# A change to a kernel

A Trainium2 kernel in raw Bass. Each change is traced through the code before it is run; then its result is given, and at the end why.

## The inputs

From the reference program:

~~~python
kernel_name = 'mk_flamingo_gated_d1_seqx_r4_db9ae3'
~~~

The reference program's inputs, by name, type and shape:

~~~text
x: float32 [16, 256, 256]
ctx_1024: float32 [16, 77, 256]
fside_Bx16xSxS2_0: float32 [16, 16, 256, 77]
fside_SxS2_0: float32 [256, 77]
mask_BxS2_bf0: bool [16, 77]
g_xattn: float32 [1]
g_ffn: float32 [1]
L0_xattn_Wq: float32 [256, 256]
L0_xattn_bq: float32 [256]
L0_xattn_Wk: float32 [256, 256]
L0_xattn_bk: float32 [256]
L0_xattn_Wv: float32 [256, 256]
L0_xattn_bv: float32 [256]
L0_xattn_Wo: float32 [256, 256]
L0_xattn_bo: float32 [256]
L0_ffn_shared_up: float32 [2, 128, 256]
L0_ffn_shared_down: float32 [2, 256, 128]
L0_ffn_routed_up: float32 [16, 128, 256]
L0_ffn_routed_down: float32 [16, 256, 128]
L0_ffn_router_w: float32 [16, 256]
~~~

## The kernel

This version passes the check below. Parts that the changes do not touch are left out, as marked.

~~~python
from contextlib import ExitStack
from itertools import product
import concourse.bass as bass
from concourse import mybir
F32 = mybir.dt.float32
U8 = mybir.dt.uint8
U32 = mybir.dt.uint32
I32 = mybir.dt.int32
ALU = mybir.AluOpType
ACT = mybir.ActivationFunctionType
X = mybir.AxisListType.X
B, T, E = 16, 256, 256
H, D, S = 16, 16, 77
N_SHARED, N_ROUTED, TOP_K, HID = 2, 16, 4, 128
# ... lines 15 to 17 left out
P = 128
TOK = 512
G = B * T // TOK
TILES = TOK // P
BPG = TOK // T
C = E // P
HPC = H // C
QN = 4
RG = P // QN
QH = H // QN
QW = QH * S
KB_W = 2 * S
ROW_GROUPS = 4
RS = 3
HEADS = [HPC * c + 2 * g + h for g in range(QN) for c in range(C) for h in range(2)]
HALF = HPC * S
HCH = -(-HALF // P)
HSP = HCH * P
# ... lines 36 to 42 stand in the diff
DUMMY = [N_ROUTED * c for c in CAP]
BLOCKS = [((b - a) * TOK * TOP_K + N_ROUTED * (P - 1)) // P for a, b in SEGS]
PAIRS = [-(-n // 2) for n in BLOCKS]
FIRST_PAIR = [sum(PAIRS[:s]) for s in range(len(SEGS))]
NPAIR = sum(PAIRS)
SEG_PAIR = [s for s in range(len(SEGS)) for _ in range(PAIRS[s])]
MAXJ = max(b - a for a, b in SEGS) * TILES
ROW = 258
YROWS = TOP_K + 1
LIST_STEP = 8
PAD_PARTS = 4
XG, YR, CR = 10, 5, 4
# ... lines 55 to 58 left out
VB = 2
V_PIECES = []
for _h in range(HPC):
    _r = _h * S
    while _r < (_h + 1) * S:
        _k = _r // P
        _n = min((_h + 1) * S, (_k + 1) * P) - _r
        V_PIECES.append((_h, _r - _h * S, _n, _k, _r % P))
        _r += _n
ROUTER_STEPS = 24
# ... lines 69 to 261 stand in the diff
    pairs = [(q,) for q in range(NPAIR)]
    if step == "DOWN" and engine != "PE":
        return [(q,) for (q,) in pairs if q % 2 == TAKES_Y[engine]]
    if step in ("RIN", "TURN", "STAGE", "UP", "DOWN", "SPREAD"):
        return pairs
    if step == "DU":
        return [(e,) for e in range(N_ROUTED)]
    if step == "DW":
        return list(product(range(N_ROUTED), range(BPG)))
# ... lines 271 to 292 left out
    for step, idx in ORDER["PE"]:
# ... lines 294 to 309 left out
def block_program(nc, x, ctxT, mask, attn_mask, g_x, g_f, wkvT, wqoT, bqk, bo, bv, wffn, wr, ident_c, tri_c, const_c,
                  ones_c, pad, out):
    with ExitStack() as es:
        def sb(name, shape, dt=F32):
            return es.enter_context(nc.sbuf_tensor(name, shape, dt))
        def sem(name):
            return es.enter_context(nc.semaphore(name))
        def sems(name, k):
            return [sem(f"{name}{i}") for i in range(k)]
# ... lines 319 to 340 left out
        xrow = sb("xrow", [P, 2, TILES, TOP_K, ROW])
# ... lines 342 to 404 left out
        bank_full, bank_free = sems("bank_full", NBANK), sems("bank_free", NBANK)
        bias_in, bv_in, am_in, ident_in, consts_in, ctx_in, kv_in, qo_in, small_in, ctx_rest_in, rt_in = (sem(s) for s in (
            "bias_in", "bv_in", "am_in", "ident_in", "consts_in", "ctx_in", "kv_in", "qo_in", "small_in", "ctx_rest_in",
            "rt_in"))
        ws_in, wr_in = sem("ws_in"), sem("wr_in")
        k_stored, ones_in = sems("k_stored", len(KW)), sem("ones_in")
        v_stored = sems("v_stored", VB)
        k_zeroed, v_zeroed, rows_zeroed, half_made = (sem(s) for s in (
            "k_zeroed", "v_zeroed", "rows_zeroed", "half_made"))
        tan_done, tbo_done = sem("tan_done"), sem("tbo_done")
        x_loaded, mask_loaded, mask_neg, mask_ready = (sem(s) for s in (
            "x_loaded", "mask_loaded", "mask_neg", "mask_ready"))
        ln_stats, ln_aggr = sems("ln_stats", 2), sems("ln_aggr", 2)
        ln_var, ln_rstd = sems("ln_var", 2), sems("ln_rstd", 2)
# ... lines 419 to 426 stand in the diff
        xg_in, y_out = sems("xg_in", XG), sems("y_out", XG)
        staged, y_act, y_dve = sem("staged"), sem("y_act"), sem("y_dve")
        x1_stored = sems("x1_stored", 2)
        c_in, c_out = sems("c_in", CR), sems("c_out", CR)
        c_part, c_sum = sem("c_part"), sem("c_sum")
        gated, out_stored = sem("gated"), sem("out_stored")
# ... lines 433 to 435 left out
        mask_v = mask.rearrange("(g b) s -> g (b s)", b=BPG)
        def bc_mid(ap, k):
            return ap.unsqueeze(1).to_broadcast([ap.shape[0], k, ap.shape[1]])
# ... lines 439 to 462 left out
        def _(sp):
# ... lines 464 to 482 left out
            def key_blocks(b):
                r = b % 2
                if b < 2:
                    sp.wait_ge(k_zeroed, 1)
                    for m in range(C):
                        wait_free(sp, ("K", (0, m)))
                else:
                    wait_full(sp, ("S", ((b - 2) // BPG, 2 * (b % BPG) + 1, QN - 1)))
# ... lines 491 to 493 left out
                for h8 in range(HPC):
                    rows = slice(D * h8, D * h8 + D)
# ... lines 496 to 500 left out
                    sp.dma_start(k_blk[rows, r, :, S * h:S * h + S], src).then_inc(kblk_loaded[r], 16)
            def value_blocks(b):
# ... lines 503 to 505 left out
                else:
                    wait_full(sp, ("PV", ((b - 2) // BPG, 2 * (b % BPG) + 1)))
                sp.wait_ge(v_stored[i % VB], 16 * (i // VB + 1))
                v_b = v_scr[i][:, j * E:(j + 1) * E].rearrange("s (c d) -> s c d", c=C)
                for h8, s0, rows, k, p0 in V_PIECES:
                    sp.dma_start(v_blk[p0:p0 + rows, r, :, k, D * h8:D * h8 + D],
                                 v_b[s0:s0 + rows, :, D * h8:D * h8 + D]).then_inc(vblk_loaded[r], 16)
            def load_experts(part):
                if part == 0:
                    sp.dma_start(w_ffn[:, 0:N_SHARED, :].rearrange("p a n -> p (a n)"), wffn[:, 0:N_SHARED * 512])\
                        .then_inc(ws_in, 16)
# ... lines 517 to 522 stand in the diff
                    wait_free(sp, ("W", (n, j)))
                sp.dma_start(x1_v[s][n - SEGS[s][0]][:, :, TOP_K, :], x_res[:, n % 2, :, :]).then_inc(x1_stored[n % 2], 16)
            def store_table(s):
# ... lines 526 to 541 left out
            def rows_in(q):
                s, r = SEG_PAIR[q], q % XG
                if q == FIRST_PAIR[s]:
                    sp.wait_ge(tab_in, 16 * (s + 1))
                    sp.wait_ge(pads_out, 16 * (len(SEGS) + N_ROUTED * (s + 1)))
                    for k in range(2):
                        sp.wait_ge(rows_out[k], 16 * TILES * TOP_K * len(range(k, SEGS[s][1], 2)))
# ... lines 549 to 599 left out
            for step, idx in ORDER["SP"]:
# ... lines 601 to 612 left out
                elif step == "MASKIN" and idx[0]:
                    load_mask(*idx)
                elif step == "KOUT":
                    store_keys(*idx)
                elif step == "VOUT":
                    store_values(*idx)
                elif step == "KB":
                    key_blocks(*idx)
                elif step == "VB":
# ... lines 622 to 627 stand in the diff
                    store_table(*idx)
                elif step == "PADS":
                    pad_lists(*idx)
                elif step == "TABLE":
                    load_table(*idx)
                elif step == "RIN":
                    rows_in(*idx)
                elif step == "FETCH":
# ... lines 636 to 644 left out
        def _(act):
# ... lines 646 to 655 left out
            def take_xt(n, c):
                u = ("XT", (n, c))
                wait_full(act, u)
                nc.scalar.activation(xq_t[:, c, :], bank(u)[:, :], ACT.Copy).then_inc(bank_free[BANK[u]], 1)
# ... lines 660 to 664 left out
            def exps(n, t, c):
                act.wait_ge(max_done, 2 * (TILES * n + t) + c + 1)
                r = (TILES * n + t) % RS
                for h in range(HPC):
                    s = scr[:, r, c, S * h:S * h + S]
                    last = nc.scalar.activation(s, s, ACT.Exp, bias=nmx[:, r, HPC * c + h:HPC * c + h + 1])
                last.then_inc(exp_done, 1)
            def take_pt(n, t, i):
                u = ("PT", (n, t, i))
                k = min(4, NCH - 4 * i)
                wait_full(act, u)
                nc.scalar.activation(p_t[:, t % 2, 4 * i:4 * i + k, :].rearrange("p k n -> p (k n)"),
                                     bank(u)[:, 0:k * P], ACT.Copy).then_inc(bank_free[BANK[u]], 1)
            def take_ot(n, j):
                u = ("OT", (n, j))
# ... lines 680 to 691 stand in the diff
                nc.scalar.activation(x2_t[:, :, T * j:T * j + T], bank(u)[:, :].rearrange("p (c n) -> p c n", c=C),
                                     ACT.Copy).then_inc(bank_free[BANK[u]], 1)
            def router_exp(n):
                act.wait_ge(r_shifted, n + 1)
                nc.scalar.activation(r_exp[:, :, :], r_exp[:, :, :], ACT.Exp).then_inc(r_exped, 1)
            def take_u(n, i):
                u = ("U", (n, i))
# ... lines 699 to 704 left out
            def take_turned(q):
                u = ("TURN", (q,))
                wait_full(act, u)
                nc.scalar.activation(x_t[:, q % 2, :], bank(u)[:, :], ACT.Copy).then_inc(bank_free[BANK[u]], 1)
# ... lines 709 to 712 left out
            def take_y(q):
# ... lines 714 to 717 left out
                for b in range(2):
                    last = nc.scalar.activation(y_sb[:, q % YR, b, :], bank(u)[:, b * E:(b + 1) * E], ACT.Copy,
                                                scale=xg[:, q % XG, b, E + 1:E + 2])
                last.then_inc(bank_free[BANK[u]], 1)
            act.wait_ge(bias_in, 16)
            for step, idx in ORDER["ACT"]:
# ... lines 724 to 727 left out
                elif step == "Q":
# ... lines 729 to 732 left out
                elif step == "EXP":
                    exps(*idx)
                elif step == "PT":
# ... lines 736 to 743 stand in the diff
                    router_exp(*idx)
                elif step == "U":
                    take_u(*idx)
                elif step == "DU":
                    gelu_all(*idx)
                elif step == "TURN":
                    take_turned(*idx)
                elif step == "UP":
# ... lines 752 to 755 left out
        def _(dve):
# ... lines 757 to 759 left out
            def take_v(i):
# ... lines 761 to 763 left out
                if i >= VB:
                    dve.wait_ge(v_stored[i % VB], 16 * (i // VB))
                wait_full(dve, u)
                nc.vector.tensor_tensor(v_st[0:S, i % VB, :].rearrange("p (j n) -> p j n", j=2),
                                        bank(u)[0:S, :].rearrange("p (j n) -> p j n", j=2),
                                        bc_mid(bv_b[0:S, :], 2), ALU.add).then_inc(bank_free[BANK[u]], 1)
# ... lines 770 to 838 left out
            def residual(n, j):
                u = ("O", (n, j))
                rows = x_res[:, n % 2, 2 * j:2 * j + 2, :]
# ... lines 842 to 866 left out
            def pick_experts(n):
# ... lines 868 to 905 left out
                rows = xrow[:, n % 2, :, :, :].rearrange("p t k w -> p (t k) w")
# ... lines 907 to 993 left out
            def shared_out(n, j):
                u = ("W", (n, j))
                rows = x_res[:, n % 2, 2 * j:2 * j + 2, :]
# ... lines 997 to 1000 left out
            def gated_out(e, j):
# ... lines 1002 to 1006 left out
                for t in (2 * j, 2 * j + 1):
                    rows = x_res[:, (G - 1) % 2, t, :]
                    last = nc.vector.scalar_tensor_tensor(out=rows, in0=bank(u)[:, (t % 2) * E:(t % 2 + 1) * E],
# ... lines 1010 to 1012 left out
            def stage(q):
# ... lines 1014 to 1021 left out
                for b in range(2):
                    e = experts[2 * ((q - FIRST_PAIR[s]) % LIST_STEP) + b]
                    last = nc.vector.tensor_copy(w_up[:, q % 2, b, :],
                                                 w_ffn[:, bass.ds(e, 1), 0:2 * P].rearrange("p a n -> p (a n)"))
                last.then_inc(staged, 1)
            def take_y(q):
# ... lines 1028 to 1031 left out
                for b in range(2):
                    last = nc.vector.tensor_scalar(y_sb[:, q % YR, b, :], bank(u)[:, b * E:(b + 1) * E],
# ... lines 1034 to 1046 left out
            for step, idx in ORDER["DVE"]:
# ... lines 1048 to 1085 left out
                elif step == "SUM":
                    add_up(*idx)
        @block.gpsimd
        def _(pool):
            bound = nc.gpsimd.alloc_register("bound")
            def root(k, done, t0, t1):
                pool.wait_ge(ln_var[k], done)
                nc.gpsimd.tensor_tensor(rstd[:, k, t0:t1], ve[:, k, t0:t1], neg_half[:, t0:t1], ALU.pow)\
                    .then_inc(ln_rstd[k], 1)
# ... lines 1095 to 1101 stand in the diff
                        xrow[:, n % 2, t, k, :], None).then_inc(rows_out[n % 2], 16)
            def spread(q):
                s, u = SEG_PAIR[q], ("DOWN", (q,))
# ... lines 1105 to 1113 left out
            nc.gpsimd.memset(xrow[:, :, :, :, E:ROW], 0.0).then_inc(rows_zeroed, 1)
# ... lines 1115 to 1126 left out
        def _(pe):
# ... lines 1128 to 1173 left out
            def scores(n, t, i):
# ... lines 1175 to 1183 left out
                for c in range(C):
                    for g in groups:
                        u, rows = ("S", (n, t, g)), slice(RG * g, RG * g + RG)
# ... lines 1187 to 1372 left out
def kernel(x, ctx_1024, fside_Bx16xSxS2_0, fside_SxS2_0, mask_BxS2_bf0, g_xattn, g_ffn, L0_xattn_Wq, L0_xattn_bq,
# ... lines 1374 to 1389 left out
    rows = [np.arange(N_ROUTED)] + [np.arange(N_ROUTED) * cap for cap in CAP] + [np.arange(MAXJ) * P]
# ... lines 1391 to 1421 left out
~~~

## The check

Each version is built for the chip and then run in the instruction-level simulator with its race detector on. The run must end, and the outputs must be finite and agree with the reference within bounds. A version can fail by a data race, a semaphore race, a deadlock, NaN or inf, wrong values, a read of memory that it has not written, or a refusal by the build. The simulator fills memory that was never written with NaN and refuses most reads of bytes that still belong to an earlier tile.

## Change 1, to the kernel above

~~~diff
--- before.py
+++ after.py
@@ -36,7 +36,7 @@
 NCH = C * HCH
 VW = P + HPC
 CTX = B * S
-SEGS = ((0, 5), (5, 7))
+SEGS = ((0, 4), (4, 7))
 ROUTED = SEGS[-1][1]
 SEG_OF = [s for s, (a, b) in enumerate(SEGS) for _ in range(a, b)]
 CAP = [(b - a) * TOK + P for a, b in SEGS]
@@ -69,193 +69,193 @@
 TABLE_STEPS = 18
 DUE = {
     "PE": {
-        "K": (859, 999, 2180, 2394, 3655, 5281,),
-        "V": (1139, 1414, 1933, 2534, 3416, 3891, 5774, 5947,),
-        "XT": (1312, 1356, 3328, 3372, 6164, 6208, 12049, 12093, 16148, 16192, 20024, 20068, 23900, 23944, 30456,
-            31597,),
-        "Q": (1587, 1760, 4534, 4751, 8956, 9129, 12962, 13179, 17091, 17482, 20967, 21358, 24843, 25234, 32490,
-            33125,),
-        "S": (2106, 2125, 2143, 2162, 2320, 2339, 2357, 2376, 2707, 2726, 2744, 2763, 5207, 5226, 5244, 5263, 5700,
-            5719, 5737, 5756, 6418, 6437, 6455, 6474, 7067, 7086, 7104, 7123, 7776, 7795, 7813, 7832, 10082, 10101,
-            10119, 10138, 10434, 10453, 10471, 10490, 10764, 10783, 10801, 10820, 11354, 11373, 11391, 11410, 14172,
-            14191, 14209, 14228, 14716, 14735, 14753, 14772, 15021, 15040, 15058, 15077, 15547, 15566, 15584, 15603,
-            18048, 18067, 18085, 18104, 18592, 18611, 18629, 18648, 18897, 18916, 18934, 18953, 19423, 19442, 19460,
-            19479, 21924, 21943, 21961, 21980, 22468, 22487, 22505, 22524, 22773, 22792, 22810, 22829, 23299, 23318,
-            23336, 23355, 26041, 26060, 26078, 26097, 26350, 26369, 26387, 26406, 26604, 26623, 26641, 26660, 27196,
-            27215, 27233, 27252, 34479, 34498, 34516, 34535, 37173, 37192, 37210, 37229, 39278, 39297, 39315, 39334,
-            39568, 39587, 39605, 39624,),
-        "PT": (3084, 3128, 3172, 3272, 3589, 3633, 5097, 5141, 5185, 6120, 6256, 6300, 6727, 6897, 6941, 7591, 7635,
-            7679, 7701, 8129, 8173, 9972, 10016, 10060, 11011, 11055, 11099, 11242, 11663, 11707, 11888, 13698,
-            13915, 13937, 14025, 14069, 14790, 14946, 14990, 15503, 15621, 15665, 16350, 17655, 17916, 17938, 17982,
-            18026, 18666, 18822, 18866, 19379, 19497, 19541, 20226, 21531, 21792, 21814, 21858, 21902, 22542, 22698,
-            22742, 23255, 23373, 23417, 24102, 25407, 25668, 25690, 25734, 25778, 26851, 26895, 26939, 27084, 27505,
-            27549, 27703, 28721, 28765, 28787, 29062, 34457, 35420, 36649, 36693, 39524, 39914, 40973, 42276, 42507,
-            42897, 43704, 44526, 44570,),
-        "PV": (4064, 4299, 5421, 6492, 7356, 7850, 9737, 10199, 11428, 12510, 14246, 14481, 15268, 15792, 18122,
-            18357, 19144, 19668, 21998, 22233, 23020, 23544, 25806, 26115, 27270, 28269, 33760, 35185, 38409, 41678,
-            43381, 44752,),
-        "OT": (4707, 6853, 8211, 10593, 13135, 14898, 16236, 18774, 20112, 22650, 23988, 26487, 30412, 35556, 42096,
-            45174,),
-        "O": (4924, 7183, 8439, 10838, 13352, 15095, 16574, 18971, 20450, 22847, 24326, 26678, 30962, 35780, 42551,
-            45357,),
-        "X2": (5656, 8085, 9347, 11932, 13981, 16027, 17699, 19903, 21575, 23779, 25451, 27592, 32446, 36422, 43337,
-            46077,),
-        "R": (8259, 12158, 16394, 20270, 24146, 27917, 36721, 46943,),
-        "RK": (9302, 12917, 17264, 21140, 25016, 28676, 37593,),
-        "U": (8612, 8784, 12338, 12745, 16747, 16919, 20623, 20795, 24499, 24671, 28097, 28504, 38644, 39352, 47395,
-            48219,),
-        "W": (9391, 9564, 13525, 13742, 17309, 17743, 21185, 21619, 25061, 25495, 29417, 31641, 40995, 42724, 48853,
-            49658,),
-        "DU": (50293, 52196, 53841, 54014, 54535, 54708, 55229, 55402, 55923, 56096, 56617, 56790, 57311, 57484,
-            58005, 58178,),
-        "DW": (50928, 51477, 52736, 53380, 54187, 54274, 54361, 54448, 54881, 54968, 55055, 55142, 55575, 55662,
-            55749, 55836, 56269, 56356, 56443, 56530, 56963, 57050, 57137, 57224, 57657, 57744, 57831, 57918, 58351,
-            58438, 58525, 58612,),
-        "TURN": (28892, 29015, 29290, 29334, 30324, 30368, 30874, 30918, 31509, 31553, 32358, 32402, 33037, 33081,
-            33672, 33716, 34369, 34413, 35097, 35141, 35692, 35736, 36561, 36605, 37085, 37129, 37638, 38039, 38365,
-            39190, 39234, 39826, 39870, 40389, 40885, 40929, 41260, 41913, 41957, 42232, 42919, 43616, 43660, 44482,
-            44592, 45218, 45622, 45666, 45897, 46033, 46855, 46899, 47307, 47351, 48131, 48175, 48765, 48809, 49570,
-            49614, 50205, 50249, 50840, 50884, 51389, 51433, 52108, 52152, 52648, 52692, 53292, 53336,),
-        "UP": (29106, 29198, 29950, 30042, 30500, 30592, 31135, 31227, 31814, 31906, 32663, 32755, 33298, 33390,
-            33995, 34087, 34553, 34645, 35464, 35600, 36143, 36235, 36901, 36993, 37501, 37947, 38083, 38816, 38908,
-            39642, 39734, 40205, 40297, 40793, 41168, 41494, 41586, 42140, 42415, 43153, 43245, 44108, 44200, 44660,
-            45082, 45530, 45805, 45941, 46311, 46403, 47123, 47215, 47757, 47849, 48391, 48483, 49026, 49118, 49831,
-            49923, 50466, 50558, 51015, 51107, 51564, 51656, 52369, 52461, 52918, 53010, 53467, 53559,),
-        "DOWN": (29590, 29855, 30134, 30229, 30684, 30779, 31319, 31414, 31998, 32263, 32847, 32942, 33482, 33577,
-            34179, 34274, 34737, 35002, 35953, 36048, 36327, 36466, 37311, 37406, 37682, 38175, 38270, 39000, 39095,
-            40015, 40110, 40433, 40528, 41304, 41399, 42001, 42320, 42963, 43058, 43748, 43843, 44292, 44387, 44987,
-            45262, 45710, 46121, 46216, 46495, 46760, 47567, 47662, 47941, 48036, 48575, 48670, 49210, 49475, 50015,
-            50110, 50650, 50745, 51199, 51294, 51748, 52013, 52553, 52823, 53102, 53197, 53651, 53746,),
+        "K": (859, 999, 1933, 2147, 2534, 3734,),
+        "V": (1139, 1414, 2361, 3383, 3874, 5264, 5790, 6007,),
+        "XT": (1312, 1356, 3295, 3339, 6246, 6290, 11601, 11645, 16290, 16334, 20118, 20162, 26617, 26661, 31257,
+            31577,),
+        "Q": (1587, 1760, 4517, 4734, 7355, 7572, 12086, 12483, 16661, 16878, 20806, 21152, 26980, 27153, 33197,
+            33682,),
+        "S": (2073, 2092, 2110, 2129, 2287, 2306, 2324, 2343, 2674, 2693, 2711, 2730, 5190, 5209, 5227, 5246, 5716,
+            5735, 5753, 5772, 7046, 7065, 7083, 7102, 7969, 7988, 8006, 8025, 8771, 8790, 8808, 8827, 9235, 9254,
+            9272, 9291, 9922, 9941, 9959, 9978, 10479, 10498, 10516, 10535, 11733, 11752, 11770, 11789, 14019, 14038,
+            14056, 14075, 14328, 14347, 14365, 14384, 14701, 14720, 14738, 14757, 15291, 15310, 15328, 15347, 18201,
+            18220, 18238, 18257, 18510, 18529, 18547, 18566, 18887, 18906, 18924, 18943, 19477, 19496, 19514, 19533,
+            21563, 21582, 21600, 21619, 22284, 22303, 22321, 22340, 22668, 22687, 22705, 22724, 23407, 23426, 23444,
+            23463, 28744, 28763, 28781, 28800, 29321, 29340, 29358, 29377, 32528, 32547, 32565, 32584, 34463, 34482,
+            34500, 34519, 36057, 36076, 36094, 36113, 36685, 36704, 36722, 36741, 37306, 37325, 37343, 37362, 39460,
+            39479, 39497, 39516,),
+        "PT": (3051, 3095, 3139, 3239, 3556, 3600, 5080, 5124, 5168, 5963, 6180, 6224, 6586, 6767, 6811, 7925, 8215,
+            8259, 9338, 9596, 9640, 9860, 10231, 10275, 10423, 10832, 10876, 11036, 11362, 11579, 11689, 12829,
+            12873, 13563, 13607, 13997, 14948, 14992, 15036, 15179, 15600, 15644, 15825, 16378, 16422, 17631, 17675,
+            17763, 19134, 19178, 19222, 19365, 19830, 20096, 20629, 20673, 21325, 21519, 22218, 22262, 22624, 22821,
+            22865, 23319, 23481, 23525, 23732, 24253, 24297, 26016, 28505, 28722, 29484, 30049, 30093, 31213, 32102,
+            32506, 33638, 33855, 33899, 35220, 35529, 35709, 37262, 37413, 37457, 38640, 38729, 38773, 40022, 40613,
+            40701, 40767, 42269, 42313,),
+        "PV": (4047, 4282, 5437, 6351, 7120, 8536, 9996, 10553, 11127, 11807, 13112, 14093, 15365, 16055, 17224,
+            18275, 19551, 20394, 21637, 22389, 23084, 24018, 24491, 28862, 30890, 32690, 34629, 36131, 38177, 39225,
+            41436, 42474,),
+        "OT": (4690, 6707, 9018, 11080, 12439, 14454, 16834, 18640, 20762, 22777, 24815, 29277, 33109, 36553, 39798,
+            42896,),
+        "O": (4907, 6873, 9388, 11406, 12656, 14775, 17051, 18961, 20979, 22911, 25583, 29528, 33370, 36824, 40066,
+            43079,),
+        "X2": (5672, 7528, 10788, 12042, 13519, 15685, 17719, 19786, 23363, 23680, 26573, 30292, 34324, 37571, 42038,
+            43928,),
+        "R": (7745, 12259, 15875, 19916, 23838, 30523, 37902, 44468,),
+        "RK": (8491, 13067, 16616, 20717, 24770, 31488, 38684,),
+        "U": (8043, 8281, 12895, 13347, 16444, 17459, 20222, 21347, 24319, 25844, 31621, 34152, 39053, 39534, 44923,
+            45652,),
+        "W": (8845, 9062, 13651, 13824, 17855, 18028, 21872, 22045, 27788, 28549, 35047, 35264, 40811, 43663, 46286,
+            47091,),
+        "DU": (47726, 50319, 52225, 53588, 54217, 54390, 54911, 55084, 55605, 55778, 56299, 56472, 56993, 57166,
+            57687, 57860,),
+        "DW": (49054, 49957, 50818, 51136, 52765, 53270, 53948, 54130, 54563, 54650, 54737, 54824, 55257, 55344,
+            55431, 55518, 55951, 56038, 56125, 56212, 56645, 56732, 56819, 56906, 57339, 57426, 57513, 57600, 58033,
+            58120, 58207, 58294,),
+        "TURN": (24726, 24859, 24995, 25756, 25800, 26339, 26797, 26841, 27700, 27744, 28818, 29189, 29233, 29888,
+            31125, 31169, 31533, 32602, 32646, 33153, 33921, 34959, 35003, 35573, 35731, 36597, 36641, 37707, 37751,
+            38596, 38795, 39934, 39978, 40657, 40723, 41763, 41902, 42430, 42940, 43344, 43388, 43619, 43972, 44835,
+            44879, 45564, 45608, 46198, 46242, 47003, 47047, 47638, 47682, 48178, 48409, 48453, 48966, 49010, 49590,
+            49634, 50044, 50275, 50774, 51092, 51410, 51454, 52137, 52181, 52677, 52721, 53226, 53544,),
+        "UP": (24903, 25039, 25491, 26155, 26247, 26705, 27326, 27418, 27961, 28053, 29097, 29796, 30431, 30798,
+            31396, 31918, 32010, 32925, 33017, 34060, 34537, 35437, 35617, 35965, 36461, 37479, 37615, 38412, 38504,
+            39706, 39842, 40429, 40521, 41344, 41671, 41946, 42177, 42804, 43252, 43527, 43836, 44376, 44743, 45190,
+            45282, 45824, 45916, 46459, 46551, 47264, 47356, 47899, 47991, 48317, 48592, 48684, 49141, 49233, 49773,
+            49865, 50183, 50682, 51000, 51318, 51593, 51685, 52398, 52490, 52947, 53039, 53452, 53856,),
+        "DOWN": (25131, 25396, 26060, 26383, 26478, 26885, 27510, 27605, 28145, 28410, 29701, 30336, 30703, 31301,
+            31823, 32146, 32241, 33543, 33965, 34368, 34864, 35775, 35870, 36366, 36997, 37807, 38082, 38863, 38958,
+            40239, 40334, 40984, 41079, 41807, 42082, 42335, 42709, 42984, 43432, 44016, 44111, 44648, 45095, 45374,
+            45469, 46008, 46103, 46643, 46738, 47448, 47543, 48083, 48222, 48497, 48776, 48871, 49325, 49678, 50088,
+            50492, 50587, 50905, 51223, 51498, 51777, 52042, 52582, 52852, 53131, 53357, 53761, 54035,),
     },
     "ACT": {
-        "K": (1027, 1167, 4226, 4286, 4845, 5449,),
-        "XT": (1384, 1434, 3918, 4176, 6304, 8251, 12185, 12443, 16404, 16662, 20280, 20538, 24156, 24414, 30560,
-            31695,),
-        "Q": (1788, 1961, 4735, 4952, 9182, 9472, 13331, 13391, 17580, 17895, 21456, 21771, 25332, 25647, 32710,
-            33326,),
-        "EXP": (2456, 2792, 3000, 3355, 3619, 3968, 5832, 6040, 6445, 6653, 6917, 7266, 7474, 7829, 8498, 8726,
-            10432, 10818, 11026, 11381, 11672, 12235, 12757, 13451, 14522, 14730, 15138, 15346, 16096, 16454, 16788,
-            17244, 18398, 18606, 19014, 19222, 19808, 20330, 20664, 21120, 22274, 22482, 22890, 23098, 23684, 24206,
-            24540, 24996, 26402, 26660, 26868, 27223, 27487, 28000, 28284, 28680, 34945, 35480, 39096, 39631, 40555,
-            41390, 42133, 43073,),
-        "PT": (3208, 3264, 3320, 3563, 3827, 3883, 5169, 5225, 5281, 6248, 6354, 6410, 6861, 7175, 7231, 7682, 7738,
-            7794, 8351, 8407, 8463, 10044, 10100, 10156, 11234, 11290, 11346, 11589, 11880, 12150, 12493, 13787,
-            14164, 14199, 14255, 14311, 14938, 15044, 15100, 15575, 15693, 15749, 16732, 17955, 18011, 18046, 18102,
-            18158, 18814, 18920, 18976, 19451, 19569, 19625, 20608, 21831, 21887, 21922, 21978, 22034, 22690, 22796,
-            22852, 23327, 23445, 23501, 24484, 25707, 25763, 25798, 25854, 25910, 27076, 27132, 27188, 27431, 27909,
-            27965, 28228, 29073, 29186, 29603, 29659, 34555, 36060, 36827, 36883, 40161, 40217, 41090, 42661, 42717,
-            42981, 43866, 44652, 44708,),
-        "OT": (4795, 7125, 8301, 10768, 13281, 14994, 16354, 18870, 20230, 22746, 24106, 26610, 30510, 35688, 42469,
-            45246,),
-        "COPY": (5618, 8037, 9258, 11936, 13950, 15932, 17681, 20016, 21557, 23892, 25433, 27695, 32382, 36414,),
-        "X2": (5782, 8201, 9422, 12100, 14114, 16304, 17845, 20180, 21721, 24056, 25597, 27859, 32660, 36663, 43409,
-            46162,),
-        "REXP": (8706, 12549, 16712, 20588, 24464, 28208, 36987, 47209,),
-        "U": (8934, 9122, 12569, 13093, 16996, 17184, 20872, 21060, 24748, 24936, 28492, 29221, 38844, 40398, 47679,
-            48419,),
-        "DU": (50494, 52397, 54042, 54215, 54736, 54909, 55430, 55603, 56124, 56297, 56818, 56991, 57512, 57685,
-            58206, 58379,),
-        "TURN": (29016, 29129, 29489, 29546, 30396, 30453, 30946, 31003, 31581, 31638, 32546, 32603, 33109, 33166,
-            33744, 33801, 34441, 34498, 35366, 35423, 35946, 36003, 36713, 36770, 37343, 37400, 37710, 38111, 38478,
-            39517, 39574, 40047, 40104, 40498, 40976, 41033, 41333, 42019, 42076, 42604, 43016, 43752, 43809, 44595,
-            44743, 45296, 45694, 45751, 45969, 46105, 46927, 46984, 47565, 47622, 48203, 48260, 48837, 48894, 49642,
-            49699, 50277, 50334, 50912, 50969, 51461, 51518, 52180, 52237, 52761, 52818, 53364, 53421,),
-        "UP": (29409, 29449, 30070, 30162, 30620, 30712, 31255, 31347, 31934, 32026, 32783, 32875, 33418, 33510,
-            34115, 34207, 34673, 34765, 35738, 35906, 36263, 36355, 37135, 37303, 37621, 38067, 38203, 38936, 39028,
-            39839, 40007, 40358, 40458, 41125, 41293, 41811, 41979, 42773, 42941, 43544, 43712, 44228, 44320, 44800,
-            45202, 45650, 45925, 46061, 46431, 46523, 47357, 47525, 47877, 47969, 48511, 48603, 49146, 49238, 49951,
-            50043, 50586, 50678, 51135, 51227, 51684, 51776, 52489, 52581, 53038, 53130, 53587, 53679,),
-        "DOWN": (29883, 30257, 30807, 31442, 32291, 32970, 33605, 34302, 35281, 36116, 36578, 37457, 37975, 38393,
-            39432, 40273, 40891, 41726, 42519, 43459, 44136, 44510, 45385, 46244, 46788, 47739, 48064, 48698, 49503,
-            50138, 50773, 51322, 52041, 52676, 53225, 53774,),
+        "K": (1027, 1167, 4193, 4253, 4828, 4888,),
+        "XT": (1384, 1434, 3885, 4143, 6956, 7006, 11732, 11990, 16484, 16534, 20359, 20617, 26736, 26786, 32110,
+            32256,),
+        "Q": (1788, 1961, 4718, 4948, 7556, 8173, 12452, 12790, 16863, 17309, 21017, 21473, 27181, 27354, 33993,
+            34234,),
+        "EXP": (2423, 2759, 2967, 3322, 3586, 3935, 5679, 5937, 6343, 6551, 7681, 7889, 8994, 9380, 9644, 9943,
+            10207, 10506, 10770, 11119, 11433, 11782, 12244, 12582, 14369, 14755, 14963, 15318, 15609, 16014, 16276,
+            16973, 18555, 18941, 19149, 19504, 20096, 20409, 21137, 21756, 22381, 22589, 22994, 23202, 23516, 23865,
+            24129, 25533, 29094, 29705, 30645, 31311, 32878, 33432, 34826, 35304, 36430, 36984, 37981, 38479, 39241,
+            39577, 40333, 41167,),
+        "PT": (3175, 3231, 3287, 3530, 3794, 3850, 5152, 5208, 5264, 6145, 6252, 6308, 6759, 6865, 6921, 8117, 8431,
+            8487, 9588, 9852, 9908, 10151, 10415, 10471, 10714, 11028, 11084, 11377, 11641, 11697, 12040, 12901,
+            12957, 13657, 13713, 14047, 15171, 15227, 15283, 15526, 15867, 15923, 15958, 16584, 16640, 17897, 17953,
+            18009, 19357, 19413, 19469, 19712, 19908, 20324, 20905, 20961, 21533, 22092, 22290, 22346, 22797, 22903,
+            22959, 23410, 23724, 23830, 24073, 24357, 24413, 26336, 28577, 28772, 30351, 30457, 30610, 31929, 32200,
+            32619, 34053, 34294, 34350, 35777, 35833, 35946, 37519, 37575, 37889, 38952, 39008, 39064, 40217, 40962,
+            41075, 41756, 42341, 42397,),
+        "OT": (4778, 6815, 9330, 11327, 12512, 14705, 16923, 18891, 20855, 22853, 24887, 29430, 33214, 36766, 39973,
+            42968,),
+        "X2": (5887, 7616, 10978, 12114, 13607, 15817, 17847, 19858, 23466, 23780, 26686, 30407, 34442, 37799, 42110,
+            44000,),
+        "REXP": (8097, 12562, 16222, 20304, 24337, 30981, 38317, 44734,),
+        "U": (8243, 8522, 13095, 13547, 16675, 17659, 20667, 21568, 24519, 26151, 32306, 34492, 39785, 40273, 45164,
+            45852,),
+        "DU": (47927, 50520, 52426, 53789, 54418, 54591, 55112, 55285, 55806, 55979, 56500, 56673, 57194, 57367,
+            57888, 58061,),
+        "TURN": (24798, 24937, 25067, 26037, 26094, 26432, 26876, 26933, 27772, 27829, 28890, 29648, 30294, 30513,
+            31254, 31815, 31872, 32674, 32731, 33936, 34385, 35247, 35512, 35889, 35981, 37405, 37462, 37924, 38422,
+            38895, 39184, 40103, 40160, 41018, 41110, 41852, 41974, 42502, 43018, 43416, 43473, 43691, 44050, 45050,
+            45107, 45677, 45734, 46311, 46368, 47116, 47173, 47751, 47808, 48250, 48481, 48538, 49038, 49095, 49703,
+            49760, 50116, 50347, 50846, 51164, 51482, 51539, 52209, 52266, 52790, 52847, 53339, 53616,),
+        "UP": (25023, 25159, 25869, 26296, 26392, 26836, 27446, 27538, 28081, 28173, 29480, 30126, 30570, 31086,
+            31647, 32070, 32160, 33264, 33768, 34194, 34657, 35569, 35737, 36123, 36816, 37631, 37849, 38687, 38855,
+            40023, 40063, 40754, 40922, 41588, 41812, 42066, 42297, 42924, 43372, 43647, 43956, 44496, 44882, 45310,
+            45402, 45944, 46036, 46579, 46671, 47384, 47476, 48019, 48111, 48437, 48712, 48804, 49261, 49353, 49893,
+            49985, 50303, 50802, 51120, 51438, 51713, 51805, 52518, 52610, 53067, 53159, 53572, 53976,),
+        "DOWN": (25424, 26211, 26601, 27633, 28438, 30041, 31001, 31985, 32534, 34109, 35162, 36038, 37320, 38337,
+            39099, 40669, 41503, 42205, 42832, 43555, 44404, 45224, 45592, 46226, 47031, 47666, 48345, 48899, 49618,
+            50211, 50710, 51346, 52070, 52705, 53254, 53884,),
     },
     "DVE": {
-        "V": (1340, 1615, 3491, 3560, 4647, 4831, 6921, 6990,),
-        "LN1": (530, 2840, 5012, 11352, 15653, 19529, 23405, 29112,),
-        "LN1B": (831, 3158, 5988, 11901, 16000, 19876, 23752, 29696,),
-        "MASK": (1118, 5888, 8279, 12357, 16667, 20543, 24419, 27992,),
-        "ROWS": (1418, 3629, 10585, 14675, 18551, 22427, 27862, 32473,),
-        "S": (2208, 2249, 2290, 2331, 2524, 2565, 2606, 2647, 3035, 3076, 3117, 3298, 5411, 5452, 5493, 5610, 6128,
-            6169, 6210, 6251, 6520, 6561, 6602, 6643, 7169, 7210, 7251, 7292, 7878, 7919, 7960, 8001, 10184, 10225,
-            10266, 10307, 10715, 10756, 10797, 10838, 11031, 11150, 11311, 11547, 12041, 12082, 12123, 12164, 14274,
-            14315, 14356, 14397, 14890, 14931, 14972, 15013, 15206, 15247, 15288, 15407, 16301, 16342, 16383, 16424,
-            18150, 18191, 18232, 18273, 18766, 18807, 18848, 18889, 19082, 19123, 19164, 19283, 20177, 20218, 20259,
-            20300, 22026, 22067, 22108, 22149, 22642, 22683, 22724, 22765, 22958, 22999, 23040, 23159, 24053, 24094,
-            24135, 24176, 26154, 26195, 26236, 26277, 26555, 26596, 26637, 26678, 26871, 26990, 27151, 27192, 27385,
-            27426, 27467, 27669, 34581, 34622, 34663, 34762, 38647, 38746, 38787, 38828, 39380, 39421, 39462, 39503,
-            39696, 39737, 39836, 40105,),
-        "MAX": (2372, 2448, 2688, 2764, 3339, 3415, 5651, 5812, 6292, 6368, 6684, 6845, 7333, 7487, 8042, 8203,
-            10348, 10424, 10879, 10955, 11588, 11664, 12205, 12281, 14438, 14599, 15054, 15130, 15924, 16225, 16465,
-            16541, 18314, 18475, 18930, 19006, 19724, 20101, 20341, 20417, 22190, 22351, 22806, 22882, 23600, 23977,
-            24217, 24293, 26318, 26479, 26719, 26795, 27233, 27309, 27710, 27786, 34861, 34937, 39012, 39233, 39544,
-            39620, 40233, 40309,),
-        "PV": (4327, 4562, 5727, 6760, 7683, 8118, 10000, 10500, 11740, 12907, 14514, 14805, 15568, 16140, 18390,
-            18681, 19444, 20016, 22266, 22557, 23320, 23892, 26069, 26394, 27584, 29365, 34023, 35448, 38869, 41941,
-            43644, 45015,),
-        "O": (5207, 7409, 8640, 11072, 13553, 15329, 17097, 19205, 20973, 23081, 24849, 26912, 31163, 35981, 42763,
-            45558,),
-        "LN2": (5291, 7563, 8724, 11191, 13637, 15448, 17181, 19324, 21057, 23200, 24933, 27031, 31247, 36065, 42847,
-            45642,),
-        "LN2B": (5534, 7789, 9174, 11825, 13866, 15848, 17597, 19800, 21473, 23676, 25349, 27508, 32298, 36330,
-            43236, 45920,),
-        "R": (8467, 12457, 16617, 20493, 24369, 28125, 36929, 47151,),
-        "GATE": (8844, 12577, 16767, 20643, 24519, 28236, 37249, 47393,),
-        "IDX": (9375, 12992, 17337, 21213, 25089, 28794, 37724,),
-        "W": (9635, 9765, 13757, 13943, 17673, 17944, 21549, 21820, 25885, 25963, 29618, 31842, 41196, 42967, 49054,
-            49859,),
-        "DW": (51043, 51769, 52851, 53495, 54302, 54390, 54478, 54566, 54996, 55084, 55172, 55260, 55690, 55778,
-            55866, 55954, 56507, 56595, 56683, 56771, 57174, 57262, 57350, 57438, 57836, 57924, 58012, 58100, 58498,
-            58586, 58674, 58762,),
-        "TABLE": (25425, 38042,),
-        "STAGE": (28566, 29054, 29307, 29450, 30070, 30162, 30620, 30712, 31367, 31682, 31934, 32026, 32783, 32875,
-            33418, 33510, 34115, 34349, 34704, 34803, 35584, 35720, 36272, 36406, 37021, 37666, 37984, 38589, 38688,
-            38954, 39088, 39778, 39877, 40385, 40449, 40913, 41288, 41614, 41706, 42260, 42535, 43312, 43376, 44228,
-            44320, 44780, 45202, 45762, 45996, 46230, 46431, 46523, 47243, 47335, 47965, 48265, 48633, 48948, 49146,
-            49238, 50092, 50156, 50663, 50727, 51135, 51369, 51711, 51857, 52530, 52594, 53038, 53130,),
-        "DOWN": (29978, 30352, 30902, 31595, 32386, 33065, 33700, 34407, 35125, 36185, 36589, 37579, 38502, 39146,
-            40146, 40556, 41427, 42124, 43086, 43871, 44415, 45110, 45833, 46339, 46883, 47878, 48178, 48861, 49617,
-            50233, 50868, 51427, 52136, 52946, 53320, 53894,),
-        "SUM": (47723, 48023, 48323, 48478, 49462, 49937, 50320, 50508, 51556, 51965, 52375, 52694, 53739, 54056,
-            54654, 54809, 55348, 55512, 56042, 56197, 56352, 56859, 57019, 57526, 57681, 58188, 58343, 58850,),
+        "V": (1340, 1615, 3458, 3657, 4776, 6388, 7749, 7818,),
+        "LN1": (530, 2807, 4956, 10755, 15248, 19434, 25196, 30013,),
+        "LN1B": (831, 3125, 5932, 11117, 15762, 19746, 26394, 30546,),
+        "MASK": (1118, 5832, 9534, 12312, 17019, 21863, 25670, 35037,),
+        "ROWS": (1418, 3527, 10148, 14522, 18708, 23672, 29247, 36052,),
+        "S": (2175, 2216, 2257, 2298, 2491, 2532, 2573, 2614, 3002, 3043, 3084, 3265, 5355, 5396, 5437, 5554, 6072,
+            6113, 6154, 6195, 7152, 7313, 7354, 7395, 8071, 8112, 8483, 8524, 9062, 9103, 9144, 9185, 9712, 9873,
+            9914, 9955, 10363, 10404, 10445, 10562, 11035, 11076, 11257, 11298, 11835, 11876, 11993, 12034, 14121,
+            14162, 14203, 14244, 14652, 14693, 14734, 14775, 14968, 15087, 15443, 15484, 15978, 16019, 16060, 16151,
+            18307, 18348, 18389, 18430, 18838, 18879, 18920, 18961, 19154, 19273, 19705, 19971, 20214, 20255, 20296,
+            20752, 22048, 22089, 22130, 22171, 22520, 22561, 22602, 22643, 22921, 22962, 23003, 23044, 23802, 23843,
+            23884, 23925, 28846, 28887, 28928, 28969, 29435, 29476, 29517, 29558, 32630, 32671, 32712, 32753, 34578,
+            34619, 34660, 34701, 36182, 36223, 36264, 36305, 36792, 36833, 36874, 36915, 37408, 37525, 37566, 37665,
+            39768, 39809, 39908, 39949,),
+        "MAX": (2339, 2415, 2655, 2731, 3306, 3382, 5595, 5671, 6236, 6312, 7597, 7673, 8910, 8986, 9226, 9302, 9996,
+            10072, 10603, 10679, 11339, 11500, 12160, 12236, 14285, 14446, 14816, 14892, 15525, 15902, 16192, 16683,
+            18471, 18632, 19002, 19078, 20012, 20088, 21053, 21667, 22212, 22288, 22769, 22845, 23085, 23520, 23966,
+            25449, 29010, 29086, 29599, 29675, 32794, 32870, 34742, 34818, 36346, 36594, 36956, 37110, 37706, 37840,
+            40218, 40637,),
+        "PV": (4310, 4545, 5747, 6614, 7512, 8825, 10278, 10950, 11415, 12075, 13476, 14361, 15677, 16598, 17487,
+            18547, 19886, 20667, 21963, 22684, 23435, 24708, 24793, 29162, 31339, 32953, 34894, 36422, 38675, 39625,
+            41699, 42737,),
+        "O": (5151, 7074, 9634, 11607, 12920, 15009, 17252, 19195, 21589, 23161, 25784, 29751, 33571, 37032, 40294,
+            43280,),
+        "LN2": (5235, 7193, 9753, 11691, 13004, 15128, 17336, 19314, 21743, 23315, 25868, 29835, 33655, 37186, 40459,
+            43364,),
+        "LN2B": (5478, 7436, 10486, 11917, 13400, 15601, 17633, 19629, 23239, 23596, 26260, 30208, 33888, 37449,
+            41920, 43788,),
+        "R": (7953, 12467, 16101, 20164, 24270, 30744, 38110, 44676,),
+        "GATE": (8153, 12590, 16268, 20337, 24378, 31009, 38345, 44921,),
+        "IDX": (8565, 13140, 16759, 20793, 24878, 31744, 38760,),
+        "W": (9378, 9456, 13852, 14025, 18056, 18229, 22364, 22442, 27989, 28750, 35248, 35465, 41012, 43864, 46488,
+            47292,),
+        "DW": (49169, 50101, 50933, 51348, 52880, 53385, 54063, 54245, 54678, 54766, 54854, 54942, 55480, 55568,
+            55656, 55744, 56142, 56230, 56318, 56406, 56804, 56892, 56980, 57068, 57466, 57554, 57642, 57730, 58148,
+            58236, 58324, 58412,),
+        "TABLE": (21129, 39107,),
+        "STAGE": (24042, 24320, 25138, 25391, 25612, 26336, 26621, 26825, 27446, 27680, 28081, 28173, 29377, 29955,
+            30686, 30918, 31516, 32038, 32130, 33045, 33137, 34180, 34979, 35557, 35737, 36670, 36734, 37607, 37782,
+            39567, 39710, 39850, 39990, 40579, 40713, 41464, 41791, 42083, 42297, 42924, 43484, 43718, 43956, 44496,
+            44863, 45406, 45470, 45947, 46260, 46579, 46671, 47384, 47718, 48019, 48319, 48437, 48712, 48946, 49412,
+            49476, 50043, 50189, 50303, 50802, 51120, 51438, 51713, 51805, 52518, 52610, 53067, 53159,),
+        "DOWN": (25525, 26534, 27008, 27738, 28533, 30459, 31424, 32269, 33775, 34491, 35965, 36507, 37930, 39020,
+            40372, 41107, 41996, 42458, 43107, 44139, 44771, 45528, 46173, 46766, 47631, 48232, 48620, 49004, 49801,
+            50615, 51028, 51621, 52165, 52975, 53480, 54158,),
+        "SUM": (45251, 45615, 45792, 46018, 47066, 47476, 47795, 48077, 49257, 49534, 49888, 50391, 51990, 52252,
+            52668, 53219, 55099, 55325, 55832, 55987, 56494, 56649, 57156, 57311, 57818, 57973, 58500, 58655,),
     },
     "POOL": {
-        "RT1": (733, 3043, 5215, 11765, 15856, 19732, 23608, 29570,),
-        "RT2": (5419, 7691, 8852, 11675, 13768, 15576, 17309, 19637, 21185, 23513, 25061, 27389, 32200, 36193, 43138,
-            45770,),
-        "SCAT": (9643, 10151, 10659, 11167, 13260, 13858, 14366, 14874, 17605, 18113, 18621, 19129, 21481, 21989,
-            22497, 23005, 25357, 25865, 26373, 26881, 29062, 29660, 32290, 34322, 38058, 39328, 40344, 41360,),
-        "SPREAD": (30168, 30422, 30676, 30930, 31184, 31438, 31692, 31946, 32798, 33052, 33306, 33560, 33814, 34068,
-            34830, 35084, 35338, 35592, 36283, 36537, 36791, 37045, 37550, 37804, 38566, 38820, 39074, 39836, 40090,
-            40852, 41106, 41868, 42122, 42376, 42630, 42884, 43228, 43482, 43736, 43990, 44244, 44510, 44764, 45205,
-            45478, 45928, 46337, 46591, 46881, 47135, 47832, 48086, 48340, 48594, 48848, 49102, 49596, 49850, 50231,
-            50485, 50866, 51120, 51415, 51669, 52134, 52388, 52769, 53041, 53318, 53572, 53867, 54121,),
+        "RT1": (733, 3010, 5159, 10958, 15530, 19637, 26252, 30388,),
+        "RT2": (5363, 7321, 10357, 11819, 13132, 15440, 17535, 19442, 23093, 23443, 26162, 29963, 33790, 37314,
+            41822, 43690,),
+        "SCAT": (8833, 9341, 9849, 10447, 13408, 13916, 14424, 14932, 17027, 17625, 18133, 18641, 21061, 21569,
+            22077, 22585, 25146, 26596, 27358, 28374, 32012, 33028, 34134, 34896, 39028, 39536, 40298, 41060,),
+        "SPREAD": (25654, 25908, 26342, 27104, 27866, 28120, 28882, 29136, 29390, 29644, 30134, 30554, 31094, 31519,
+            32520, 32774, 33536, 33880, 34642, 35404, 35658, 36060, 36314, 36602, 37413, 38025, 38430, 40044, 40806,
+            41568, 41912, 42166, 42420, 42674, 42928, 43182, 43436, 43780, 44034, 44288, 44542, 44866, 45317, 45623,
+            45877, 46268, 46522, 46861, 47124, 47726, 47980, 48327, 48581, 48835, 49089, 49343, 49711, 49965, 50304,
+            50710, 50964, 51218, 51472, 51726, 52163, 52417, 52798, 53070, 53347, 53601, 53977, 54253,),
     },
     "SP": {
-        "XIN": (151, 2360, 4500, 10966, 15248, 19124, 23000, 28077,),
+        "XIN": (151, 2360, 4458, 10360, 14860, 19042, 24462, 29629,),
         "L_1": (2780,),
         "L_S": (4542,),
         "W_IN": (3200, 4878,),
-        "KOUT": (1772, 4416, 5802,),
-        "VOUT": (2318, 2402, 4374, 4458, 5760, 5844, 7360, 7402,),
-        "KB": (1268, 1814, 2444, 5424, 6520, 7878, 11008, 11456, 15290, 15649, 19166, 19525, 23042, 23401, 28119,
-            30303,),
-        "VB": (3366, 3870, 4920, 6856, 8214, 10462, 12773, 14744, 16055, 18620, 19931, 22496, 23807, 27489, 29799,
-            35622,),
-        "X1": (9851, 14029, 18030, 21906, 27447, 31961, 43153,),
-        "MASKIN": (0, 1226, 5996, 8718, 12465, 16775, 20651, 24527,),
-        "OUT": (58770, 58858,),
-        "TABLE1": (25893, 38510,),
-        "TABLE": (27993, 40266,),
-        "PADS": (25935, 26313, 26691, 27069, 38552, 38930, 39308, 39686,),
-        "RIN": (28455, 28724, 28825, 28926, 29026, 29127, 29228, 29329, 29430, 29698, 30639, 30844, 31098, 31352,
-            31606, 31860, 32114, 32383, 33220, 33474, 33728, 33982, 34236, 34490, 35252, 35521, 36126, 36227, 36705,
-            36959, 37213, 37467, 37972, 38241, 40064, 40165, 40350, 40451, 40551, 41274, 41528, 42290, 42544, 42798,
-            43052, 43306, 43650, 43904, 44158, 44427, 44666, 44932, 45186, 45627, 45900, 46350, 46759, 47028, 47303,
-            47643, 48598, 48741, 48884, 49026, 49553, 50056, 50713, 50855, 51056, 51198, 51761, 52170,),
-        "FETCH": (47129, 47171, 47213, 47255, 48842, 48984, 49127, 49169, 50813, 50963, 51156, 51299, 52918, 53056,
-            53376, 53511, 54859, 54958, 55058, 55556, 55827, 56098, 56595, 56640, 56756, 57514, 57559, 58207,),
-        "STORE": (47886, 48186, 48486, 48699, 49822, 50156, 50483, 50671, 51719, 52128, 52538, 52857, 53902, 54219,
-            54817, 55000, 55511, 55675, 56205, 56360, 56515, 57022, 57182, 57689, 57844, 58351, 58506, 59013,),
+        "KOUT": (1772, 4374, 5844,),
+        "VOUT": (2318, 2402, 4416, 4500, 5886, 6465, 7826, 7895,),
+        "KB": (1268, 1814, 2444, 5424, 7148, 9303, 10024, 11835, 14902, 15393, 19084, 19579, 24705, 26318, 30142,
+            34565,),
+        "VB": (3366, 3870, 4920, 6614, 8799, 10816, 12255, 14356, 16318, 18538, 20657, 23235, 25713, 29125, 33211,
+            36394,),
+        "COPY": (5760, 7520, 10570, 12171, 13484, 15729, 17717, 19915, 23823, 23907, 26654, 30478, 34059, 37533,),
+        "X1": (9639, 14111, 18315, 23193, 28836, 35551, 43959,),
+        "MASKIN": (0, 1226, 5940, 9681, 12759, 17127, 23151, 26940,),
+        "OUT": (58420, 58508,),
+        "TABLE1": (21597, 39575,),
+        "TABLE": (23739, 41331,),
+        "PADS": (21639, 22017, 22395, 22773, 39617, 39995, 40373, 40751,),
+        "RIN": (23991, 24260, 24361, 24504, 24604, 25041, 25142, 25243, 25344, 25612, 26217, 26738, 26839, 27536,
+            28288, 28542, 29671, 29940, 30041, 30562, 30662, 31037, 31516, 31941, 32942, 33715, 33958, 34302, 35064,
+            35826, 36080, 36898, 36999, 37268, 37835, 38447, 38852, 41129, 41230, 41990, 42334, 42603, 42842, 43096,
+            43350, 43604, 43858, 44202, 44456, 44725, 44994, 45340, 46223, 46431, 46573, 46840, 47271, 48205, 48305,
+            48569, 48712, 48981, 49662, 50093, 50481, 50750, 50851, 50952, 51179, 51349, 51719, 52399,),
+        "FETCH": (44826, 44868, 44910, 44952, 46338, 46531, 46674, 46716, 48448, 48490, 48670, 49082, 51095, 51137,
+            51279, 51819, 54675, 54717, 54759, 54801, 55820, 55865, 56513, 56559, 57207, 57252, 57900, 57945,),
+        "STORE": (45441, 45778, 45955, 46181, 47229, 47639, 47958, 48406, 49420, 49763, 50051, 51053, 52153, 52500,
+            52831, 53382, 55262, 55488, 55995, 56150, 56657, 56812, 57319, 57474, 57987, 58136, 58663, 58818,),
     },
 }
 def indices(engine, step):
@@ -419,8 +419,9 @@
         xn_ready, row_ready, xr_ready = sem("xn_ready"), sem("row_ready"), sem("xr_ready")
         kblk_loaded, vblk_loaded = sems("kblk_loaded", 2), sems("vblk_loaded", 2)
         max_done, exp_done, rden_done = sem("max_done"), sem("exp_done"), sem("rden_done")
-        router, r_shifted, r_exped, selected, slots_ready, copied = (sem(s) for s in (
-            "router", "r_shifted", "r_exped", "selected", "slots_ready", "copied"))
+        router, r_shifted, r_exped, selected, slots_ready = (sem(s) for s in (
+            "router", "r_shifted", "r_exped", "selected", "slots_ready"))
+        copied = sems("copied", BPG)
         rows_out = sems("rows_out", 2)
         tabled, pads_known, tab_ready, tab_out, tab_in, pads_out = (sem(s) for s in (
             "tabled", "pads_known", "tab_ready", "tab_out", "tab_in", "pads_out"))
@@ -517,6 +518,11 @@
                 else:
                     sp.dma_start(w_ffn[:, N_SHARED:, :].rearrange("p a n -> p (a n)"), wffn[:, N_SHARED * 512:])\
                         .then_inc(wr_in, 16)
+            def copy_rows(n, j):
+                sp.wait_ge(row_ready, TILES * n + 2 * j + 2)
+                for t in (2 * j, 2 * j + 1):
+                    rows = xrow[:, n % 2, t, :, 0:E]
+                    sp.dma_start(rows[:, 1:, :], rows[:, 0:1, :].to_broadcast([P, TOP_K - 1, E])).then_inc(copied[j], 16)
             def store_x1(n):
                 s = SEG_OF[n]
                 for j in range(BPG):
@@ -622,6 +628,8 @@
                     value_blocks(*idx)
                 elif step == "W_IN":
                     load_experts(*idx)
+                elif step == "COPY":
+                    copy_rows(*idx)
                 elif step == "X1":
                     store_x1(*idx)
                 elif step == "TABLE1":
@@ -680,12 +688,6 @@
                 wait_full(act, u)
                 nc.scalar.activation(o_t[:, :, T * j:T * j + T], bank(u)[:, :].rearrange("p (c n) -> p c n", c=C),
                                      ACT.Copy).then_inc(bank_free[BANK[u]], 1)
-            def copy_rows(n, j):
-                act.wait_ge(row_ready, TILES * n + 2 * j + 2)
-                for t in (2 * j, 2 * j + 1):
-                    last = nc.scalar.activation(xrow[:, n % 2, t, 1:TOP_K, 0:E],
-                                                bc_mid(xrow[:, n % 2, t, 0, 0:E], TOP_K - 1), ACT.Copy)
-                last.then_inc(copied, 1)
             def take_x2(n, j):
                 u = ("X2", (n, j))
                 wait_full(act, u)
@@ -736,8 +738,6 @@
                     take_pt(*idx)
                 elif step == "OT":
                     take_ot(*idx)
-                elif step == "COPY":
-                    copy_rows(*idx)
                 elif step == "X2":
                     take_x2(*idx)
                 elif step == "REXP":
@@ -1095,7 +1095,7 @@
             def scatter(n, t):
                 s = SEG_OF[n]
                 pool.wait_ge(slots_ready, n + 1)
-                pool.wait_ge(copied, BPG * n + t // 2 + 1)
+                pool.wait_ge(copied[t // 2], 32 * (n + 1))
                 for k in range(TOP_K):
                     nc.gpsimd.indirect_dma_start(
                         xs[s][:, :], bass.IndirectOffsetOnAxis(ap=slot[:, n % 2, t, k:k + 1], axis=0),
~~~

### Trace

1. The diff, in order.
 - `SEGS` becomes `((0, 4), (4, 7))`; `CAP`, `DUMMY`, `BLOCKS`, `PAIRS`, `FIRST_PAIR` and `MAXJ` follow it.
 - `DUE` is replaced for all engines. `COPY` leaves "ACT" and appears under "SP" with 14 entries.
 - `copied` goes from one semaphore to `sems("copied", BPG)`, two of them.
 - SP gains `copy_rows`: two DMAs inside `xrow`, each adding 16 to `copied[j]`, and a dispatch branch.
 - ACT loses `copy_rows` and its branch.
 - `scatter` on Pool waits `copied[t // 2] >= 32 * (n + 1)`.

2. Segment sizes. `BLOCKS` is (4·512·4 + 16·127)//128 = 10224//128 = 79 and (3·512·4 + 2032)//128 = 8176//128 = 63. `PAIRS` = 40 and 32, so `NPAIR` = 72. Before, it was 95 and 47 blocks, giving 48 + 24 = 72. RIN has 72 entries and FIRST_PAIR[1] = 40 is a multiple of `LIST_STEP` 8. `MAXJ` falls from 20 to 16. The sizes agree.

3. Does the table of segment 0 see all its groups? On DVE, IDX(3) is due at 20793 and TABLE(0) at 21129; IDX(4) is at 24878. On SP, RIN(0) at 23991 waits `rows_out[k] >= 16*TILES*TOP_K*2` = 512, groups 0 and 2 or 1 and 3. For segment 1 the counts are 4 and 3 groups, 1024 and 768. SCAT(6) ends at 41060 and the segment 1 RINs start at 41129. The counts match 16 scatters of 16 for each group.

4. Is the new DMA legal? The source is `rows[:, 0:1, :].to_broadcast([P, TOP_K - 1, E])` = [128, 3, 256], and the destination `rows[:, 1:, :]` has the same shape, columns 0 to 255 of k = 1..3. Partitions are dim 0 only, dtype F32 on both sides, and the repeat is in the source. The Trainium skill page "DMA: Bandwidth & Descriptors" lets a source repeat an element; the destination names each once. Source k = 0 and destination k = 1..3 are disjoint. Legal.

5. Are the bytes read after their writer? `sp.wait_ge(row_ready, TILES * n + 2 * j + 2)` is the wait ACT used; (0,0) waits 2, (0,1) waits 4, (2,0) waits 10, (6,1) waits 28. Columns E to ROW are not touched, so the other fields of `xrow` and the initial memset stay clear of these DMAs. The reader, `scatter`, waits on the full 32 of its half. If that count has only its own meaning, the data has landed.

6. Totals of the count. Each (n, j) gives 2·16 = 32 to `copied[j]`. After n = 0 it is 32, after n = 3 it is 128, after n = 6 it is 224; the waits are 32, 128 and 224. No deadlock arises from the totals. SP issue order for COPY also follows n: 5760, 7520, 10570, 12171, 13484, ….

7. Can increments from group n+1 meet the wait for group n? The old ACT increment came from one engine in order. Now the increments come from DMAs, and the skill page on DMA states that completion is not FIFO per issuing engine, and that with two DMAs in flight on one semaphore a wait can pass early because the later one's increments fill the count. So copy (n+1, j) must be ordered after Pool's wait on `copied[j]` for n, or after copy (n, j) completed.

8. The candidate ordering runs through Pool: RT2(n+1, j) produces the `ln_rstd` increment through `root`, LN2B(n+1, j) on DVE follows it, and the row that COPY waits for follows that normalization. SCAT(n, 0) is the first to wait `copied[0]`, SCAT(n, 2) the first for `copied[1]`. The due times are taken as the queue order; the lines that build `ORDER` and the body that raises `row_ready` are left out.
 - n = 0 to 1: SCAT(0,0) 8833 and SCAT(0,2) 9849 precede RT2(1,0) 10357. Ordered.
 - n = 1 to 2, j = 0: RT2(2,0) is 13132, SCAT(1,0) is 13408. The root comes first, so this path does not order them.
 - n = 1 to 2, j = 1: SCAT(1,2) 14424 precedes RT2(2,1) 15440. Ordered.
 - n = 2 to 3: 17027 before 17535, and 18133 before 19442. Ordered.
 - n = 3 to 4: 21061 and 22077 before 23093. Ordered.
 - n = 4 to 5: 25146 before 26162, 27358 before 29963. Ordered.
 - n = 5 to 6: 32012 before 33790, 34134 before 37314. Ordered.

9. Does anything else hold back COPY(2,0)? SP issues it at 13484, with COPY(1,0) at 10570. Between them SP has KB at 11835, COPY(1,1), VB at 12255 and MASKIN at 12759. The printed waits there concern scores, `PV`, `v_stored` and `row_ready`, none of which is raised by a copy. The row slot of n = 2 is slot 0, so a guard on its reuse concerns the scatters of n = 0 on `rows_out[0]`, not the copy of n = 1. The only printed wait on `copied` is in `scatter`, and SCAT(1,0) comes after RT2(2,0) on Pool.

10. The failing case by hand. Copy (0,0) leaves `copied[0]` at 32, known to Pool. Copy (1,0) issues two DMAs, aiming at 64. Row (2,0) can become ready with neither known complete, and copy (2,0) issues two more on the same semaphore. Pool's `wait_ge(copied[0], 64)` for SCAT(1,0) can then be met by a mix of increments of group 1 and group 2. In expected time about 2900 units separate the issues, so values would likely be right; the order is simply not established.

11. Other places. The segment waits on `rows_out` at RIN(0): scatter (4) may increment before SP reaches its wait, but the row slot of n = 4 is rewritten only after group 2's scatters if the reuse guard stands, so 512 is already reached. The removal on ACT drops only the `row_ready` wait, which goes with the copy.

12. The forecast: no certain wrong value, no deadlock and no illegal operand appears. The fault is the shared `copied[0]` between groups 1 and 2, where the new schedule puts RT2(2,0) ahead of SCAT(1,0). A detector that works on ordering should report a semaphore race. The residual doubt is the left-out `row_ready` code.

Verdict before the run: it fails with a semaphore race (chance of passing: 27 in 100).

### Result

The version failed with a semaphore race.

~~~text
SemaphoreRace: SP (I-316) increments semaphore 168:copied0 from 64 to 80 and is not ordered after Pool (I-7030)'s wait for it >= 64, which can be met by SP (I-270) (incremented it to 48), SP (I-271) (incremented it to 64) and also by SP (I-271) (incremented it to 64) and this update: on hardware the wait may pass after either.
~~~

## Trying a fix

Step 9 already found this fault. The message's wait for 64 is SCAT(1,0) on `copied[0]`; I-270 and I-271 are the two DMAs of copy (1,0), and I-316, from 64 to 80, belongs to copy (2,0). Neighbouring groups need separate counts.

~~~diff
--- before.py
+++ after.py
@@ -422,5 +422,5 @@
         router, r_shifted, r_exped, selected, slots_ready = (sem(s) for s in (
             "router", "r_shifted", "r_exped", "selected", "slots_ready"))
-        copied = sems("copied", BPG)
+        copied = sems("copied", 2 * BPG)
         rows_out = sems("rows_out", 2)
         tabled, pads_known, tab_ready, tab_out, tab_in, pads_out = (sem(s) for s in (
@@ -523,5 +523,6 @@
                 for t in (2 * j, 2 * j + 1):
                     rows = xrow[:, n % 2, t, :, 0:E]
-                    sp.dma_start(rows[:, 1:, :], rows[:, 0:1, :].to_broadcast([P, TOP_K - 1, E])).then_inc(copied[j], 16)
+                    sp.dma_start(rows[:, 1:, :], rows[:, 0:1, :].to_broadcast([P, TOP_K - 1, E]))\
+                        .then_inc(copied[BPG * (n % 2) + j], 16)
             def store_x1(n):
                 s = SEG_OF[n]
@@ -1096,5 +1097,5 @@
                 s = SEG_OF[n]
                 pool.wait_ge(slots_ready, n + 1)
-                pool.wait_ge(copied[t // 2], 32 * (n + 1))
+                pool.wait_ge(copied[BPG * (n % 2) + t // 2], 32 * (n // 2 + 1))
                 for k in range(TOP_K):
                     nc.gpsimd.indirect_dma_start(
~~~

Each `xrow` slot and half now has its own count, 128 at the end for even groups and 96 for odd ones, matching the waits. Group n + 2 reuses the slot of n, so its row likely waits for the scatters of n, which follow Pool's wait; that guard is in left-out code. Two more semaphores should fit in 256, since `copied0` is 168 and about 46 follow. A second ordering fault hidden behind the first remains the main risk. Chance of passing: 85 in 100.

The patched version passed the check.

The patched version passed the check, which confirms that the count per slot and half removes the reported race and that the totals fit the waits; it was not run on a chip. The patch cures the fault: the DMAs and the new schedule stay, at the price of two more semaphores. The guard on slot reuse was a guess at left-out lines, named as such. The feared second ordering fault did not appear.

## Why change 1 failed

For a wait for at least a count, an increment that the wait did not count must be ordered after the wait or after the increments it counted; here it was ordered after neither. Before the change, `last.then_inc(copied, 1)` came from one in-order engine (the Trainium skill, "PSUM": ScalarE's queue is strict FIFO), so each count had one meaning.

A run on a chip could go wrong: the Trainium skill, "DMA: Bandwidth & Descriptors", says such a wait can pass before the earlier data lands, and reports stale reads on trn2.

The trace in hindsight. Steps 8 and 10 decided it. Step 3 is false where it says "the segment 1 RINs start at 41129": that is entry 37, and entry 40 is 42334, still after 41060. Step 9's list "Between them SP has KB at 11835" omits VB at 10816, whose printed waits involve no copy. Step 11's reuse guard and step 8's link from LN2B to `row_ready` rest on left-out lines. The message settles the doubt over the latter for groups 1 and 2: nothing there orders the copy after the wait. In the patched version the groups on one counter are two apart, and in the due times RT2(n+2, j) stands after that half's first SCAT(n) in every case. That order reaches the copy through the same left-out lines, so it is the pass, not the printed code, that bears it out.

To carry over. When DMAs, or several engines, feed a counted wait, check for every consecutive pair of groups on one semaphore that the later group's increments are ordered after the wait for the earlier, or after the increments which that wait counted. Repeat the check when the queue order changes.
